# A change to a kernel

A Trainium2 kernel in raw Bass. Each change is traced through the code before it is run; then its result is given, and at the end why.

## The inputs

From the reference program:

~~~python
kernel_name = 'mk_rec_standalone_d1_rec_r8_23d28b'
_drawn_inputs = setup_inputs
def setup_inputs(seed: int=0):
    np.random.seed(seed)
    _w = jnp.asarray
    def _rec_inputs():
        import jax
        import jax.numpy as jnp
        _rk = jax.random.key(seed)
        r_inputs = -0.000611745 + 1.00059 * jax.random.normal(jax.random.fold_in(_rk, 1), (2048, 39, 16), jnp.float32)
        return r_inputs
    r_inputs = _rec_inputs()
    def _L0_rec_setup():
        import jax, jax.numpy as jnp
        import numpy as np
        B, M, K = (512, 39, 16)
        CIN_LAYERS = [128, 128, 128]
        key = jax.random.key(seed)
        ks = jax.random.split(key, 8)
        inputs = jax.random.normal(ks[0], (B, M, K), jnp.float32)
        params = {}
        h = M
        for i, f in enumerate(CIN_LAYERS):
            params[f'W{i}'] = jax.random.normal(ks[1 + 2 * i], (h * M, f), jnp.float32) * 0.05
            params[f'b{i}'] = jnp.zeros((f,), jnp.float32)
            h = f // 2
        out_size = sum((f // 2 for f in CIN_LAYERS))
        params['W_lin'] = jax.random.normal(ks[7], (out_size, 1), jnp.float32) * 0.05
        return {'inputs': inputs, **params}
    _L0_rec_all = _L0_rec_setup()
    _L0_rec_in = {k: v for k, v in _L0_rec_all.items() if k in ('W0', 'b0', 'W1', 'b1', 'W2', 'b2', 'W_lin')}
    del _L0_rec_all
    return {'r_inputs': r_inputs, 'L0_rec_W0': _L0_rec_in['W0'], 'L0_rec_b0': _L0_rec_in['b0'], 'L0_rec_W1': _L0_rec_in['W1'], 'L0_rec_b1': _L0_rec_in['b1'], 'L0_rec_W2': _L0_rec_in['W2'], 'L0_rec_b2': _L0_rec_in['b2'], 'L0_rec_W_lin': _L0_rec_in['W_lin']}
def setup_inputs(seed=0):
    import zlib
    import numpy as np
    out = dict(_drawn_inputs(seed))
    spreads = {'L0_rec_b0': (0.0, 0.1), 'L0_rec_b1': (0.0, 0.1), 'L0_rec_b2': (0.0, 0.458)}
    factors = {}
    for name, (base, spread) in spreads.items():
        noise = np.random.default_rng([zlib.crc32(name.encode()), seed]).standard_normal(out[name].shape)
        drawn = base * np.exp(spread * noise) if base else spread * noise
        out[name] = jnp.asarray(drawn.astype(out[name].dtype))
    for name, factor in factors.items():
        out[name] = (out[name] * factor).astype(out[name].dtype)
    return out
~~~

## The kernel

This version passes the check below.

~~~python
from contextlib import ExitStack
import concourse.bass as bass
from concourse import mybir
F32 = mybir.dt.float32
ALU = mybir.AluOpType
ACT = mybir.ActivationFunctionType
P = 128
QUAD = 32
BANK = 512
def cin_kernel(nc, x, w0, w0_mirror, w1, w2, b0, b1, b2, w_lin, out, dims):
    BATCH, M, K, F = dims
    HALF = F // 2
    NBLK = x.shape[0]
    NB = x.shape[2]
    BB = NB // K
    D = (M + 1) // 2
    DPC = P // M
    C0 = (D - 2) // DPC
    IC = M - QUAD
    ROWS0 = [DPC * M + (IC if c < 2 else 0) for c in range(C0)]
    QPT = P // QUAD
    T = M // QPT
    T2, T1 = T, T + 1
    CHUNKS = [(0, t) for t in range(T)] + [(0, T2)] + [(1, t) for t in range(T)] + [(0, T1)]
    CH = len(CHUNKS)
    ORDER = [CH - 1] + list(range(CH - 1))
    RUNS = [(0, 1), (1, 1), (2, 2), (4, 2), (6, 2), (8, 2), (10, 1), (11, 1), (12, 2), (14, 2), (16, 2), (18, 2)]
    RUN_OF = [n for n, (_, w) in enumerate(RUNS) for _ in range(w)]
    NR = len(RUNS)
    X0_GROUPS = [(0, 1), (1, 2), (2, 4), (4, C0)]
    XB_GROUPS = [(0, 1), (1, 3), (3, 5), (5, T)]
    NH = NB // BANK
    RING = 10
    U = 2
    assert NH == 2 and 2 * CH % RING == 0 and NBLK % U == 0 and HALF == 2 * QUAD and M == QPT * T + 3
    assert D == DPC * C0 + 2 and DPC * M + IC <= P
    STEPS = NBLK // U
    ROT_LOADS = [DPC + 1, DPC + 1, DPC, DPC]
    BC_T1, BC_T2 = len(XB_GROUPS), len(XB_GROUPS) + 1
    BC_LOADS = [QPT] * len(XB_GROUPS) + [1, 2]
    SMALL = 7
    ON_CHIP = range(2, C0)
    WRAP = M + DPC * C0 - 1
    W0_FIRST = (2, 4)
    W0_REST = [(0, 2), (4, C0 + 1)]
    W1_PARTS = [(CH - 1, CH), (0, 5), (5, CH - 1)]
    ORDER_FIRST = [CH - 1, *range(5), *range(T + 2, T + 6), T + 1, T, 5, 6, T + 6, T + 7, 7, 8, T + 8, T + 9]
    GATHERS = 1 + len(ON_CHIP)
    TAIL_RUNS, TAIL = 8, 12
    LAST = NBLK - 1
    assert BATCH == P // QUAD * BANK
    with ExitStack() as ctx:
        def sb(name, shape):
            return ctx.enter_context(nc.sbuf_tensor(name, shape, F32))
        def ps(name, shape):
            return ctx.enter_context(nc.psum_tensor(name, shape, F32))
        def sem(name):
            return ctx.enter_context(nc.semaphore(name))
        w0_sb = sb("w0_sb", [P, C0 + 1, F])
        w1_sb = sb("w1_sb", [P, CH, F])
        w2_sb = sb("w2_sb", [P, CH, HALF])
        bias = sb("bias", [P, 3])
        wl_col = sb("wl_col", [P, 2])
        ones = sb("ones", [P, QUAD])
        x_rep = sb("x_rep", [P, NB])
        x_rot = sb("x_rot", [P, C0, NB])
        x_seed = sb("x_seed", [P, NB])
        x_rep_s = sb("x_rep_s", [P, BANK])
        x_rot_s = sb("x_rot_s", [P, BANK])
        x_bc = sb("x_bc", [P, U, T + 2, NB])
        prev = [[sb(f"prev{l}{a}", [P, NB]) for a in range(2)] for l in (1, 2)]
        prod = sb("prod", [P, RING, NB])
        w0m_sb = prod[:, RING - 1, 0:(C0 + 1) * F].rearrange("p (c f) -> p c f", f=F)
        x_all = prod[:, 0, :]
        distance = prod[:, 1, 0:GATHERS * DPC * M]
        one_hot = prod[:, 2, 0:GATHERS * DPC * M].rearrange("p (n j) -> p n j", n=GATHERS)
        res01 = [sb("res01", [P, NB]), x_seed]
        res2 = sb("res2", [P, BANK])
        sum01 = sb("sum01", [P, BB])
        sum2 = sb("sum2", [P, BB])
        pool = sb("pool", [P, BATCH])
        left2 = sb("left2", [P, NB])
        y_sb = x_seed[:, 0:BANK]
        acc0 = ps("acc0", [P, NH, BANK])
        acc1 = ps("acc1", [P, NH, BANK])
        acc2 = ps("acc2", [P, U, BANK])
        acc_y = ps("acc_y", [P, BANK])
        spare = acc2
        w0_loaded = sem("w0_loaded")
        w0_first_loaded = sem("w0_first_loaded")
        w0_cleared = sem("w0_cleared")
        w0_ready = sem("w0_ready")
        w1_loaded = [sem(f"w1_loaded{n}") for n in range(len(W1_PARTS))]
        x_all_loaded = sem("x_all_loaded")
        distance_ready = sem("distance_ready")
        one_hot_ready = sem("one_hot_ready")
        rep_made = sem("rep_made")
        rep_copied = sem("rep_copied")
        rot_made = sem("rot_made")
        w2_loaded = sem("w2_loaded")
        small_loaded = sem("small_loaded")
        ones_ready = sem("ones_ready")
        split_loaded = sem("split_loaded")
        pairs_asked = sem("pairs_asked")
        rep_loaded = sem("rep_loaded")
        seed_cleared = sem("seed_cleared")
        seed_loaded = sem("seed_loaded")
        seed_spread = sem("seed_spread")
        rot_loaded = [sem(f"rot_loaded{g}") for g in range(len(X0_GROUPS))]
        bc_loaded = [[sem(f"bc_loaded{u}{g}") for g in range(len(XB_GROUPS) + 2)]
                     for u in range(U)]
        prod0_ready = sem("prod0_ready")
        prod_ready = sem("prod_ready")
        chunk_used = sem("chunk_used")
        split_used = sem("split_used")
        left_asked = sem("left_asked")
        acc0_full = sem("acc0_full")
        acc2_full = sem("acc2_full")
        prev_ready = [sem(f"prev{l}_ready") for l in (1, 2)]
        res01_ready = sem("res01_ready")
        res2_ready = sem("res2_ready")
        res2_cleared = sem("res2_cleared")
        sum01_ready = sem("sum01_ready")
        sum2_ready = sem("sum2_ready")
        pooled01 = sem("pooled01")
        pooled2 = sem("pooled2")
        y_ready = sem("y_ready")
        y_copied = sem("y_copied")
        y_stored = sem("y_stored")
        block = ctx.enter_context(nc.Block())
        @block.sync
        def _(sp):
            def rows_of(i, first, ap, col=0):
                base = x[i, first:first + 1, col:NB]
                return bass.AP(tensor=base.tensor, offset=base.offset, ap=ap)
            def load_split(i):
                for h in range(NH):
                    rows = slice(HALF * h, HALF * h + HALF)
                    src = rows_of(i, IC, [[NB, QUAD], [0, 2], [1, BANK]], BANK * h)
                    sp.dma_start(x_rep_s[rows, :], src).then_inc(split_loaded, 16)
                    src = rows_of(i, IC + D - 2, [[NB, QUAD], [NB, 2], [1, BANK]], BANK * h)
                    sp.dma_start(x_rot_s[rows, :], src).then_inc(split_loaded, 16)
            def load_rot(i, g):
                c0, c1 = X0_GROUPS[g]
                for d in range(DPC):
                    src = rows_of(i, DPC * c0 + d, [[NB, M], [DPC * NB, c1 - c0], [1, NB]])
                    sp.dma_start(x_rot[M * d:M * d + M, c0:c1, :], src).then_inc(rot_loaded[g], 16)
                if g < 2:
                    src = x[i, D - 2 + g:D - 2 + g + IC, :]
                    sp.dma_start(x_rot[DPC * M:DPC * M + IC, g, :], src).then_inc(rot_loaded[g], 16)
            def load_pairs(i):
                for r, n in ((0, 48), (48, 48), (96, ROWS0[0] - 96)):
                    sp.dma_start(x_rep[r:r + n, :], x[i, r % M:r % M + n, :]).then_inc(rep_loaded, 16)
                for g in range(len(X0_GROUPS)):
                    load_rot(i, g)
            def load_bc(i, u):
                for g, (t0, t1) in enumerate(XB_GROUPS):
                    for q in range(QPT):
                        src = rows_of(i, QPT * t0 + q, [[0, QUAD], [QPT * NB, t1 - t0], [1, NB]])
                        sp.dma_start(x_bc[QUAD * q:QUAD * q + QUAD, u, t0:t1, :], src).then_inc(bc_loaded[u][g], 16)
                for q in range(2):
                    src = rows_of(i, QPT * T + q, [[0, HALF], [1, NB]])
                    sp.dma_start(x_bc[HALF * q:HALF * q + HALF, u, T2, :], src).then_inc(bc_loaded[u][BC_T2], 16)
                src = rows_of(i, M - 1, [[0, P], [1, NB]])
                sp.dma_start(x_bc[:, u, T1, :], src).then_inc(bc_loaded[u][BC_T1], 16)
            for g in range(2):
                for r0, r1 in ((0, 48), (48, WRAP)):
                    sp.dma_start(x_all[HALF * g + r0:HALF * g + r1, :], x[0, r0:r1, :]).then_inc(x_all_loaded, 16)
            c = slice(*W0_FIRST)
            sp.dma_start(w0_sb[:, c, :], w0[:, c, :]).then_inc(w0_first_loaded, 16)
            sp.dma_start(w0m_sb[:, c, :], w0_mirror[:, c, :]).then_inc(w0_first_loaded, 16)
            for c0, c1 in W0_REST:
                sp.dma_start(w0_sb[:, c0:c1, :], w0[:, c0:c1, :]).then_inc(w0_loaded, 16)
                sp.dma_start(w0m_sb[:, c0:c1, :], w0_mirror[:, c0:c1, :]).then_inc(w0_loaded, 16)
            sp.dma_start(x_rep[DPC * M:DPC * M + IC, :], x[0, 0:IC, :]).then_inc(rep_loaded, 16)
            for g in range(2):
                load_rot(0, g)
            load_split(0)
            for n, (c0, c1) in enumerate(W1_PARTS):
                sp.dma_start(w1_sb[:, c0:c1, :], w1[:, c0:c1, :]).then_inc(w1_loaded[n], 16)
            sp.dma_start(w2_sb[:], w2).then_inc(w2_loaded, 16)
            sp.wait_ge(acc0_full, 1)
            load_split(1)
            load_pairs(1)
            load_bc(1, 1)
            sp.wait_ge(split_used, 2)
            load_split(2)
            sp.wait_ge(acc0_full, 2)
            load_pairs(2)
            sp.wait_ge(prod_ready, 2 * NR)
            load_bc(2, 0)
            sp.wait_ge(split_used, 3)
            load_split(3)
            sp.wait_ge(acc0_full, 3)
            load_pairs(3)
            sp.wait_ge(prod_ready, 4 * NR)
            load_bc(3, 1)
            with sp.Fori(1, STEPS - 1) as j:
                for u in range(U):
                    i = j * U + u
                    sp.wait_ge(split_used, i + 2)
                    load_split(i + 2)
                    sp.wait_ge(acc0_full, i + 2)
                    sp.sem_inc(pairs_asked, 1)
                    load_pairs(i + 2)
                    sp.wait_ge(prod_ready, i * (2 * NR) + 2 * NR)
                    load_bc(i + 2, u)
            sp.wait_ge(y_copied, 1)
            y_rows = x_seed[0:P - QUAD + 1:QUAD, 0:BANK]
            sp.dma_start(out, y_rows).then_inc(y_stored, 16)
            sp.wait_ge(y_stored, 16)
        @block.vector
        def _(dve):
            def seed(t):
                rows = ((0, HALF, T), (HALF, P, T + 1)) if t == T2 else ((0, P, T + 2 if t == T1 else t),)
                for r0, r1, row in rows:
                    nc.vector.stream_shuffle(x_bc[r0:r1, 0, t, :], x_seed[r0:r1, :],
                                             [row] * QUAD).then_inc(seed_spread, 1)
            def product_split(i):
                dve.wait_ge(split_loaded, i * (32 * NH) + 32 * NH)
                nc.vector.tensor_tensor(x_rot_s[:], x_rot_s[:], x_rep_s[:], ALU.mult).then_inc(prod0_ready, 1)
            def product0(c, rot):
                nc.vector.tensor_tensor(x_rot[0:ROWS0[c], c, :], rot, x_rep[0:ROWS0[c], :],
                                        ALU.mult).then_inc(prod0_ready, 1)
            def product0_made(n, rot):
                dve.wait_ge(rot_made, n + 1)
                product0(ON_CHIP[n], rot[0:DPC * M, :, :].rearrange("p h n -> p (h n)"))
            def products0(i):
                dve.wait_ge(rep_loaded, i * (16 * 3) + 16)
                for g, (c0, c1) in enumerate(X0_GROUPS):
                    before = 1 if g < 2 else 0
                    dve.wait_ge(rot_loaded[g], i * (16 * ROT_LOADS[g]) + before * (16 * ROT_LOADS[g]))
                    for c in range(c0, c1):
                        product0(c, x_rot[0:ROWS0[c], c, :])
            def product(layer, n, u, phase=0, order=ORDER):
                pos, w = RUNS[n]
                a, t = CHUNKS[order[pos]]
                s = (phase + pos) % RING
                old, new = prev[layer - 1][a], x_bc[:, u, t, :]
                if layer == 2 and t == T1:
                    k = slice(HALF * u, HALF * u + HALF)
                    mul = nc.vector.tensor_tensor(left2[k, :], old[k, :], new[k, :], ALU.mult)
                elif w == 2:
                    twice = old[:].rearrange("p (o n) -> p o n", o=1).to_broadcast([P, w, NB])
                    mul = nc.vector.tensor_tensor(prod[:, s:s + w, :], twice, x_bc[:, u, t:t + w, :], ALU.mult)
                elif t == T1:
                    for h in range(NH):
                        k, cols = slice(HALF * h, HALF * h + HALF), slice(BANK * h, BANK * h + BANK)
                        mul = nc.vector.tensor_tensor(prod[k, s, cols], old[k, cols], new[k, cols], ALU.mult)
                else:
                    mul = nc.vector.tensor_tensor(prod[:, s, :], old[:], new, ALU.mult)
                mul.then_inc(prod_ready, 1)
            def products1_seeded():
                spread = {0: 1, 1: 2, 2: 4, 3: 6, 7: 8, 8: 10, 10: 12}
                late = {6: (T2,), 7: (5, 6), 9: (7, 8)}
                for n, (pos, w) in enumerate(RUNS):
                    if n in spread:
                        dve.wait_ge(seed_spread, spread[n])
                    if pos in (0, 6):
                        dve.wait_ge(prev_ready[0], 1 if pos == 0 else 2)
                    dve.wait_ge(chunk_used, pos + w)
                    product(1, n, 0, order=ORDER_FIRST)
                    for t in late.get(n, ()):
                        seed(t)
            def products1(i, u, loads, first, phase=0):
                group = {t0: g for g, (t0, _) in enumerate(XB_GROUPS)}
                group[T1], group[T2] = BC_T1, BC_T2
                for n, (pos, w) in enumerate(RUNS):
                    a, t = CHUNKS[ORDER[pos]]
                    if a == 0 and t in group:
                        dve.wait_ge(bc_loaded[u][group[t]], loads * (16 * BC_LOADS[group[t]]))
                    if pos in (0, 11):
                        dve.wait_ge(prev_ready[0], i * 2 + (1 if pos == 0 else 2))
                    dve.wait_ge(chunk_used, first + pos + w)
                    product(1, n, u, phase)
            def products2(i, u, first, part=range(NR)):
                for n in part:
                    pos, w = RUNS[n]
                    if pos in (0, 11):
                        dve.wait_ge(prev_ready[1], i * 2 + (1 if pos == 0 else 2))
                    if pos > 0:
                        dve.wait_ge(chunk_used, first + pos + w)
                    product(2, n, u)
            def channel_sum(total, res):
                return nc.vector.tensor_reduce(total[:], res[:].rearrange("p (k b) -> p b k", b=BB),
                                               mybir.AxisListType.X, ALU.add)
            def channel_sum01(i, a):
                dve.wait_ge(res01_ready, i * 2 + 3)
                dve.wait_ge(pooled01, i + 1)
                channel_sum(sum01, res01[a]).then_inc(sum01_ready, 1)
                dve.wait_ge(sum01_ready, i + 3)
                nc.vector.tensor_scalar(pool[:, bass.ds(i * BB, BB)], sum01[:], wl_col[:, 0:1], None,
                                        ALU.mult).then_inc(pooled01, 1)
            def channel_sum2(i):
                dve.wait_ge(res2_ready, i + 3)
                dve.wait_ge(pooled2, i + 1)
                channel_sum(sum2, res2).then_inc(sum2_ready, 1)
                dve.wait_ge(sum2_ready, i + 2)
                dve.wait_ge(pooled01, i + 2)
                column = pool[:, bass.ds(i * BB, BB)]
                nc.vector.scalar_tensor_tensor(column, sum2[:], wl_col[:, 1:2], column, ALU.mult,
                                               ALU.add).then_inc(pooled2, 1)
            nc.vector.memset(ones[:], 1.0).then_inc(ones_ready, 1)
            nc.vector.memset(res2[:], 0.0).then_inc(res2_cleared, 1)
            dve.sem_inc(sum01_ready, 2)
            dve.sem_inc(sum2_ready, 1)
            dve.sem_inc(pooled01, 1)
            dve.sem_inc(pooled2, 1)
            dve.wait_ge(distance_ready, 2)
            for g in range(2):
                k = slice(HALF * g, HALF * g + HALF)
                nc.vector.tensor_scalar(one_hot[k, :, :].rearrange("p n j -> p (n j)"), distance[k, :],
                                        float(HALF * g), None, ALU.is_equal).then_inc(one_hot_ready, 1)
            dve.wait_ge(w0_first_loaded, 32)
            c = slice(*W0_FIRST)
            nc.vector.tensor_tensor(w0_sb[:, c, :], w0_sb[:, c, :], w0m_sb[:, c, :], ALU.add).then_inc(w0_ready, 1)
            dve.wait_ge(rep_copied, 1)
            product0_made(0, spare)
            product0_made(1, acc1)
            dve.wait_ge(w0_loaded, 64)
            nc.vector.memset(w0m_sb[0:M, 0, :], 0.0).then_inc(w0_cleared, 1)
            dve.wait_ge(w0_cleared, 1)
            for c0, c1 in W0_REST:
                nc.vector.tensor_tensor(w0_sb[:, c0:c1, :], w0_sb[:, c0:c1, :], w0m_sb[:, c0:c1, :],
                                        ALU.add).then_inc(w0_ready, 1)
            product0_made(2, spare)
            dve.wait_ge(seed_loaded, 16 * 2 * QPT)
            seed(T1)
            product0_made(3, acc1)
            dve.wait_ge(rep_loaded, 16)
            for c in range(2):
                dve.wait_ge(rot_loaded[c], 16 * ROT_LOADS[c])
                product0(c, x_rot[0:ROWS0[c], c, :])
            product_split(0)
            for t in range(5):
                seed(t)
            products1_seeded()
            product_split(1)
            products0(1)
            products2(0, 0, CH)
            product_split(2)
            products1(1, 1, 1, 2 * CH)
            products0(2)
            dve.wait_ge(small_loaded, 16 * SMALL)
            channel_sum01(0, 0)
            products2(1, 1, 3 * CH)
            with dve.Fori(1, STEPS - 1) as j:
                for u in range(U):
                    i = j * U + u
                    product_split(i + 1)
                    products1(i, u, j + u, i * (2 * CH))
                    channel_sum2(i - 2)
                    products0(i + 1)
                    channel_sum01(i - 1, 1 - u)
                    products2(i, u, i * (2 * CH) + CH)
            n = (LAST - 1) * (2 * CH)
            product_split(LAST)
            products1(LAST - 1, 0, STEPS - 1, n)
            channel_sum2(LAST - 3)
            products0(LAST)
            channel_sum01(LAST - 2, 1)
            products2(LAST - 1, 0, n + CH, range(TAIL_RUNS))
            products1(LAST, 1, STEPS, n + CH + TAIL, TAIL)
            channel_sum2(LAST - 2)
            products2(LAST - 1, 0, n + 2 * CH, range(TAIL_RUNS, NR))
            channel_sum01(LAST - 1, 0)
            products2(LAST, 1, n + 3 * CH)
            channel_sum2(LAST - 1)
            channel_sum01(LAST, 1)
            channel_sum2(LAST)
            dve.wait_ge(y_ready, 1)
            nc.vector.tensor_copy(y_sb, acc_y[:]).then_inc(y_copied, 1)
        @block.gpsimd
        def _(pool):
            nc.gpsimd.iota(distance[:, 0:DPC * M], [[0, DPC], [-1, M]], base=0, channel_multiplier=1,
                           allow_small_or_imprecise_dtypes=True).then_inc(distance_ready, 1)
            pool.wait_ge(distance_ready, 1)
            nc.gpsimd.iota(distance[:, DPC * M:], [[-DPC, len(ON_CHIP)], [-1, DPC], [-1, M]],
                           base=-DPC * ON_CHIP[0], channel_multiplier=1,
                           allow_small_or_imprecise_dtypes=True).then_inc(distance_ready, 1)
            pool.wait_ge(distance_ready, 2)
            nc.gpsimd.memset(x_seed[:], 0.0).then_inc(seed_cleared, 1)
        @block.tensor
        def _(pe):
            def split(acc, w, rhs, start, stop):
                for h in range(NH):
                    k = slice(HALF * h, HALF * h + HALF)
                    for o in range(2):
                        f = slice(HALF * o, HALF * o + HALF)
                        mm = nc.tensor.matmul(acc[f, h, :], w[k, f], rhs[h], start=start, stop=stop)
                return mm
            def full(acc, w, rhs, start, stop):
                for h in range(NH):
                    mm = nc.tensor.matmul(acc[:, h, :], w, rhs[:, BANK * h:BANK * h + BANK], start=start, stop=stop)
                return mm
            def keep_warm(n):
                for _ in range(n):
                    nc.tensor.matmul(acc_y[:], res2[:, 0:P], res2[:], start=True, stop=True)
            def gather(acc, n):
                for h in range(NH):
                    k = slice(HALF * h, HALF * h + WRAP)
                    mm = nc.tensor.matmul(acc[0:DPC * M, h, :], one_hot[k, n, :], x_all[k, BANK * h:BANK * h + BANK],
                                          start=True, stop=True)
                return mm
            def layer0_first():
                pe.wait_ge(one_hot_ready, 2)
                pe.wait_ge(x_all_loaded, 64)
                gather(acc1, 0).then_inc(rep_made, 1)
                gather(spare, 1).then_inc(rot_made, 1)
                pe.wait_ge(rep_copied, 1)
                gather(acc1, 2).then_inc(rot_made, 1)
                for n, c in enumerate([*ON_CHIP, 0, 1]):
                    pe.wait_ge(w0_ready, 1 if c in range(*W0_FIRST) else 1 + len(W0_REST))
                    pe.wait_ge(prod0_ready, n + 1)
                    full(acc0, w0_sb[0:ROWS0[c], c, :], x_rot[0:ROWS0[c], c, :], n == 0, False)
                    if n < 2:
                        gather([spare, acc1][n], n + 3).then_inc(rot_made, 1)
                pe.wait_ge(prod0_ready, C0 + 1)
                split(acc0, w0_sb[:, C0, :], [x_rot_s[0:HALF, :], x_rot_s[HALF:P, :]],
                      False, True).then_inc(acc0_full, 1)
            def layer0_split(i):
                pe.wait_ge(prod0_ready, i * (C0 + 1) + 1)
                pe.sem_inc(left_asked, 1)
                split(acc0, w0_sb[:, C0, :], [x_rot_s[0:HALF, :], x_rot_s[HALF:P, :]],
                      True, False).then_inc(split_used, 1)
            def layer0(i):
                for c in range(C0):
                    pe.wait_ge(prod0_ready, i * (C0 + 1) + c + 2)
                    k = ROWS0[c]
                    mm = full(acc0, w0_sb[0:k, c, :], x_rot[0:k, c, :], False, c == C0 - 1)
                mm.then_inc(acc0_full, 1)
            def layer1(i, runs, phase=0, ahead=True, order=ORDER, parts=()):
                pe.wait_ge(res01_ready, i * 2 + 1)
                for pos, c in enumerate(order):
                    for n, (c0, c1) in enumerate(parts):
                        if c in range(c0, c1) and not any(k in range(c0, c1) for k in order[:pos]):
                            pe.wait_ge(w1_loaded[n], 16)
                    pe.wait_ge(prod_ready, runs + RUN_OF[pos] + 1)
                    s = (phase + pos) % RING
                    if pos == 0:
                        pe.sem_inc(left_asked, 1)
                        split(acc1, w1_sb[:, c, :], [prod[0:HALF, s, 0:BANK], prod[HALF:P, s, BANK:NB]],
                              True, False).then_inc(chunk_used, 1)
                        if ahead:
                            pe.wait_ge(res01_ready, i * 2 + 2)
                            layer0_split(i + 1)
                    else:
                        full(acc1, w1_sb[:, c, :], prod[:, s, :], False, pos == CH - 1).then_inc(chunk_used, 1)
            def layer2(i, u, runs, part=range(1, CH)):
                if part[0] == 1:
                    pe.wait_ge(res2_ready, i + 1)
                for pos in part:
                    pe.wait_ge(prod_ready, runs + RUN_OF[pos] + 1)
                    for h in range(NH):
                        mm = nc.tensor.matmul(acc2[HALF * h:HALF * h + HALF, u, :], w2_sb[:, ORDER[pos], :],
                                              prod[:, pos % RING, BANK * h:BANK * h + BANK],
                                              start=(pos == 1), stop=False)
                    mm.then_inc(chunk_used, 2 if pos == 1 else 1)
            def layer2_left(blocks=range(U)):
                for u in blocks:
                    k = slice(HALF * u, HALF * u + HALF)
                    for h in range(NH):
                        mm = nc.tensor.matmul(acc2[HALF * h:HALF * h + HALF, u, :], w2_sb[k, CH - 1, :],
                                              left2[k, BANK * h:BANK * h + BANK], start=False, stop=True)
                mm.then_inc(acc2_full, 1)
            pe.sem_inc(chunk_used, RING)
            pe.sem_inc(split_used, 1)
            pe.wait_ge(res2_cleared, 1)
            keep_warm(2)
            layer0_first()
            keep_warm(3)
            layer1(0, 0, ahead=False, order=ORDER_FIRST, parts=W1_PARTS)
            pe.wait_ge(res01_ready, 2)
            layer0_split(1)
            layer0(1)
            pe.wait_ge(w2_loaded, 16)
            layer2(0, 0, NR)
            layer1(1, 2 * NR)
            layer0(2)
            layer2(1, 1, 3 * NR)
            layer2_left()
            with pe.Fori(1, STEPS - 1) as j:
                for u in range(U):
                    i = j * U + u
                    layer1(i, i * (2 * NR))
                    layer0(i + 1)
                    layer2(i, u, i * (2 * NR) + NR)
                layer2_left()
            n = (LAST - 1) * (2 * NR)
            layer1(LAST - 1, n)
            layer0(LAST)
            layer2(LAST - 1, 0, n + NR, range(1, TAIL))
            layer1(LAST, n + NR + TAIL_RUNS, TAIL, ahead=False)
            layer2(LAST - 1, 0, n + 2 * NR, range(TAIL, CH))
            layer2_left([0])
            layer2(LAST, 1, n + 3 * NR)
            layer2_left([1])
            pe.wait_ge(ones_ready, 1)
            pe.wait_ge(pooled2, 1 + NBLK)
            for q in range(P // QUAD):
                mm = nc.tensor.matmul(acc_y[QUAD * q:QUAD * q + QUAD, :], ones[:],
                                      pool[:, BANK * q:BANK * q + BANK], start=True, stop=True)
            mm.then_inc(y_ready, 1)
        @block.scalar
        def _(act):
            def spread(dst, acc, layer):
                src = acc[HALF:P, :, :].rearrange("p h n -> p (h n)")
                for g in range(2):
                    op = nc.scalar.activation(dst[0][HALF * g:HALF * g + HALF, :], src, ACT.Relu,
                                              bias=bias[HALF:P, layer:layer + 1])
                op.then_inc(prev_ready[layer], 1)
                for q in range(QPT):
                    h = HALF + QUAD * ((q + 1) % 2)
                    op = nc.scalar.activation(dst[1][QUAD * q:QUAD * q + QUAD, :],
                                              acc[h:h + QUAD, :, :].rearrange("p h n -> p (h n)"), ACT.Relu,
                                              bias=bias[h:h + QUAD, layer:layer + 1])
                op.then_inc(prev_ready[layer], 1)
            def keep01(acc, layer, a):
                nc.scalar.activation(res01[a][HALF * layer:HALF * layer + HALF, :],
                                     acc[0:HALF, :, :].rearrange("p h n -> p (h n)"), ACT.Relu,
                                     bias=bias[0:HALF, layer:layer + 1]).then_inc(res01_ready, 1)
            def evacuate0(i, a):
                act.wait_ge(acc0_full, i + 1)
                spread(prev[0], acc0, 0)
                act.wait_ge(sum01_ready, i + 1)
                keep01(acc0, 0, a)
            def evacuate1(i, a, used):
                act.wait_ge(chunk_used, used + RING)
                spread(prev[1], acc1, 1)
                keep01(acc1, 1, a)
            def evacuate2(i, u, full):
                act.wait_ge(acc2_full, full)
                act.wait_ge(sum2_ready, i + 1)
                nc.scalar.activation(res2[:], acc2[:, u, :], ACT.Relu, bias=bias[:, 2:3]).then_inc(res2_ready, 1)
            act.wait_ge(res2_cleared, 1)
            nc.scalar.activation(sum2[0:1, 0:1], res2[0:1, 0:1], ACT.Relu)
            act.wait_ge(rep_made, 1)
            nc.scalar.activation(x_rep[0:DPC * M, :], acc1[0:DPC * M, :, :].rearrange("p h n -> p (h n)"),
                                 ACT.Copy).then_inc(rep_copied, 1)
            act.wait_ge(seed_cleared, 1)
            for q in range(QPT):
                base = x[0, q:q + 1, :]
                rows = bass.AP(tensor=base.tensor, offset=base.offset, ap=[[QPT * NB, T], [1, NB]])
                act.dma_start(x_seed[QUAD * q:QUAD * q + T, :], rows).then_inc(seed_loaded, 16)
                act.dma_start(x_seed[QUAD * q + T:QUAD * q + T + 3, :], x[0, QPT * T:M, :]).then_inc(seed_loaded, 16)
            act.dma_start(bias[:, 0:1], b0).then_inc(small_loaded, 16)
            act.dma_start(bias[:, 1:2], b1).then_inc(small_loaded, 16)
            for g in range(2):
                act.dma_start(bias[HALF * g:HALF * g + HALF, 2:3], b2[0:HALF, :]).then_inc(small_loaded, 16)
                act.dma_start(wl_col[HALF * g:HALF * g + HALF, 1:2],
                              w_lin[2 * HALF:3 * HALF, :]).then_inc(small_loaded, 16)
            act.dma_start(wl_col[:, 0:1], w_lin[0:2 * HALF, :]).then_inc(small_loaded, 16)
            act.sem_inc(res01_ready, 1)
            act.sem_inc(res2_ready, 2)
            act.wait_ge(small_loaded, 16 * SMALL)
            evacuate0(0, 0)
            for i in range(U):
                evacuate1(i, i, i * (2 * CH) + CH)
                evacuate0(i + 1, 1 - i)
            with act.Fori(1, STEPS - 1) as j:
                for u in range(U):
                    i = j * U + u
                    evacuate2(i - 2, u, j)
                    evacuate1(i, u, i * (2 * CH) + CH)
                    evacuate0(i + 1, 1 - u)
            n = (LAST - 1) * (2 * CH)
            evacuate2(LAST - 3, 0, STEPS - 1)
            evacuate1(LAST - 1, 0, n + CH)
            evacuate0(LAST, 1)
            evacuate2(LAST - 2, 1, STEPS - 1)
            act.wait_ge(prod_ready, (LAST - 1) * (2 * NR) + 3 * NR)
            evacuate1(LAST, 1, n + 2 * CH + TAIL)
            evacuate2(LAST - 1, 0, STEPS)
            evacuate2(LAST, 1, STEPS + 1)
def kernel(r_inputs, L0_rec_W0, L0_rec_b0, L0_rec_W1, L0_rec_b1, L0_rec_W2, L0_rec_b2, L0_rec_W_lin):
    import numpy as np
    import concourse.bacc as bacc
    from concourse.bass_utils import run_bass_kernel_spmd
    x, W0, W1, W2 = (np.asarray(a) for a in (r_inputs, L0_rec_W0, L0_rec_W1, L0_rec_W2))
    BATCH, M, K = x.shape
    F = W0.shape[1]
    H = F // 2
    BB = 1024 // K
    D = (M + 1) // 2
    xb = x.reshape(BATCH // BB, BB, M, K).transpose(0, 2, 3, 1).reshape(BATCH // BB, M, K * BB)
    xb = np.concatenate([xb, xb[:, 0:D - 1]], axis=1)
    C0, IC = 6, M - 32
    c, p = np.meshgrid(np.arange(C0), np.arange(128), indexing="ij")
    extra = (p >= 3 * M) & (c < 2) & (p < 3 * M + IC)
    d, i = np.where(extra, D - 2 + c, 3 * c + np.minimum(p // M, 2)), p % M
    split = np.arange(128) % 64
    d = np.concatenate([d, D - 2 + split[None] % 2]).T
    i = np.concatenate([i, IC + split[None] // 2]).T
    W0 = W0.reshape(M, M, F)
    w0, w0_mirror = W0[i, (i + d) % M], W0[(i + d) % M, i]
    T = M // 4
    chunks = [(0, t) for t in range(T + 1)] + [(1, t) for t in range(T)] + [(0, T + 1)]
    q, r = np.divmod(np.arange(128), 32)
    h = np.stack([32 * ((q + a) % 2) + r for a, _ in chunks], axis=1)
    m = np.stack([4 * t + q if t < T else 4 * T + q // 2 if t == T else 0 * q + M - 1 for _, t in chunks], axis=1)
    w1, w2 = W1[h * M + m], W2[h * M + m][:, :, 0:H]
    ins = {"x": xb, "w0": w0, "w0_mirror": w0_mirror, "w1": w1, "w2": w2,
           "b0": np.asarray(L0_rec_b0).reshape(F, 1), "b1": np.asarray(L0_rec_b1).reshape(F, 1),
           "b2": np.asarray(L0_rec_b2).reshape(F, 1), "w_lin": np.asarray(L0_rec_W_lin)}
    nc = bacc.Bacc("TRN2", target_bir_lowering=False, num_devices=1, dynamic_dma_scratch_size=1024)
    arrays, args = {}, []
    for name, v in ins.items():
        arrays[name] = np.ascontiguousarray(v)
        args.append(nc.dram_tensor(name, v.shape, mybir.dt.from_np(v.dtype), kind="ExternalInput").ap())
    args.append(nc.dram_tensor("out", (4, BATCH // 4), F32, kind="ExternalOutput").ap())
    cin_kernel(nc, *args, (BATCH, M, K, F))
    r = run_bass_kernel_spmd(nc, [arrays], core_ids=[0])
    return r.results[0]["out"].reshape(BATCH, 1)
~~~

## The check

Each version is built for the chip and then run in the instruction-level simulator with its race detector on. The run must end, and the outputs must be finite and agree with the reference within bounds. A version can fail by a data race, a semaphore race, a deadlock, NaN or inf, wrong values, a read of memory that it has not written, or a refusal by the build. The simulator fills memory that was never written with NaN and refuses most reads of bytes that still belong to an earlier tile. The race detector takes semaphore waits and drains, with what follows from them, as order. Queue order serves between TensorE's matmuls and transposes, except in the row-tile case below; on another engine it does not order a compute instruction's write after an earlier compute instruction's read, whatever the distance. It also counts as data races, when nothing orders them, two engines on one PSUM bank and 32-partition quadrant, reads included; two matmuls from different row tiles of one tiling mode into one bank and quadrant; and two Pool instructions in which different Q7 cores both read or both write the same 16 partitions, the cores being counted from each operand's start partition. A wait on an engine's compute instruction covers its earlier compute instructions. Most reads of SBUF or PSUM bytes last written under another tensor's name are refused, padding included.

## Change 1, to the kernel above

~~~diff
--- before.py
+++ after.py
@@ -39,16 +39,21 @@
     BC_T1, BC_T2 = len(XB_GROUPS), len(XB_GROUPS) + 1
     BC_LOADS = [QPT] * len(XB_GROUPS) + [1, 2]
     SMALL = 7
-    ON_CHIP = range(2, C0)
+    ON_CHIP = range(2, C0 - 1)
+    BY_DMA = [0, 1, C0 - 1]
+    LATE_GROUP = len(X0_GROUPS) - 1
     WRAP = M + DPC * C0 - 1
     W0_FIRST = (2, 4)
     W0_REST = [(0, 2), (4, C0 + 1)]
-    W1_PARTS = [(CH - 1, CH), (0, 5), (5, CH - 1)]
-    ORDER_FIRST = [CH - 1, *range(5), *range(T + 2, T + 6), T + 1, T, 5, 6, T + 6, T + 7, 7, 8, T + 8, T + 9]
+    W1_PARTS = [(0, 5), (5, CH)]
+    SEEDED = 5
+    ORDER_FIRST = [*range(5), *range(T + 1, T + 6), 5, 6, T + 6, T + 7, 7, 8, T + 8, T + 9, T, CH - 1]
+    RUNS_FIRST = [(0, 1), (1, 2), (3, 2), (5, 2), (7, 2), (9, 1), (10, 2), (12, 2), (14, 2), (16, 2), (18, 1), (19, 1)]
+    RUN_OF_FIRST = [n for n, (_, w) in enumerate(RUNS_FIRST) for _ in range(w)]
     GATHERS = 1 + len(ON_CHIP)
     TAIL_RUNS, TAIL = 8, 12
     LAST = NBLK - 1
-    assert BATCH == P // QUAD * BANK
+    assert BATCH == P // QUAD * BANK and len(RUNS_FIRST) == NR
     with ExitStack() as ctx:
         def sb(name, shape):
             return ctx.enter_context(nc.sbuf_tensor(name, shape, F32))
@@ -84,8 +89,9 @@
         acc0 = ps("acc0", [P, NH, BANK])
         acc1 = ps("acc1", [P, NH, BANK])
         acc2 = ps("acc2", [P, U, BANK])
-        acc_y = ps("acc_y", [P, BANK])
-        spare = acc2
+        acc_s = ps("acc_s", [P, NH, BANK])
+        acc_y = acc_s[:, 0, :]
+        made_in = [acc2, acc_s, acc1]
         w0_loaded = sem("w0_loaded")
         w0_first_loaded = sem("w0_first_loaded")
         w0_cleared = sem("w0_cleared")
@@ -111,6 +117,8 @@
                      for u in range(U)]
         prod0_ready = sem("prod0_ready")
         prod_ready = sem("prod_ready")
+        half_ready = sem("half_ready")
+        prev_half = [sem(f"prev_half{h}") for h in range(NH)]
         chunk_used = sem("chunk_used")
         split_used = sem("split_used")
         left_asked = sem("left_asked")
@@ -175,6 +183,9 @@
             sp.dma_start(x_rep[DPC * M:DPC * M + IC, :], x[0, 0:IC, :]).then_inc(rep_loaded, 16)
             for g in range(2):
                 load_rot(0, g)
+            for d in range(DPC):
+                src = x[0, DPC * (C0 - 1) + d:DPC * (C0 - 1) + d + M, :]
+                sp.dma_start(x_rot[M * d:M * d + M, C0 - 1, :], src).then_inc(rot_loaded[LATE_GROUP], 16)
             load_split(0)
             for n, (c0, c1) in enumerate(W1_PARTS):
                 sp.dma_start(w1_sb[:, c0:c1, :], w1[:, c0:c1, :]).then_inc(w1_loaded[n], 16)
@@ -228,12 +239,12 @@
             def products0(i):
                 dve.wait_ge(rep_loaded, i * (16 * 3) + 16)
                 for g, (c0, c1) in enumerate(X0_GROUPS):
-                    before = 1 if g < 2 else 0
+                    before = 1 if g < 2 or g == LATE_GROUP else 0
                     dve.wait_ge(rot_loaded[g], i * (16 * ROT_LOADS[g]) + before * (16 * ROT_LOADS[g]))
                     for c in range(c0, c1):
                         product0(c, x_rot[0:ROWS0[c], c, :])
-            def product(layer, n, u, phase=0, order=ORDER):
-                pos, w = RUNS[n]
+            def product(layer, n, u, phase=0, order=ORDER, runs=RUNS):
+                pos, w = runs[n]
                 a, t = CHUNKS[order[pos]]
                 s = (phase + pos) % RING
                 old, new = prev[layer - 1][a], x_bc[:, u, t, :]
@@ -251,16 +262,24 @@
                     mul = nc.vector.tensor_tensor(prod[:, s, :], old[:], new, ALU.mult)
                 mul.then_inc(prod_ready, 1)
             def products1_seeded():
-                spread = {0: 1, 1: 2, 2: 4, 3: 6, 7: 8, 8: 10, 10: 12}
-                late = {6: (T2,), 7: (5, 6), 9: (7, 8)}
-                for n, (pos, w) in enumerate(RUNS):
+                seeds = {3: (5,), 4: (6,), 6: (7,), 7: (8,), 9: (T2,), 10: (T1,)}
+                spread = {1: 3, 2: 5, 6: 7, 8: 9, 10: 11, 11: 12}
+                for h in range(NH):
+                    cols = slice(BANK * h, BANK * h + BANK)
+                    if h == 0:
+                        dve.wait_ge(seed_spread, 1)
+                    dve.wait_ge(prev_half[h], 1)
+                    nc.vector.tensor_tensor(prod[:, 0, cols], prev[0][0][:, cols], x_bc[:, 0, 0, cols],
+                                            ALU.mult).then_inc([half_ready, prod_ready][h], 1)
+                for n in range(1, NR):
+                    pos, w = RUNS_FIRST[n]
                     if n in spread:
                         dve.wait_ge(seed_spread, spread[n])
-                    if pos in (0, 6):
-                        dve.wait_ge(prev_ready[0], 1 if pos == 0 else 2)
+                    if n == 3:
+                        dve.wait_ge(prev_ready[0], 2)
                     dve.wait_ge(chunk_used, pos + w)
-                    product(1, n, 0, order=ORDER_FIRST)
-                    for t in late.get(n, ()):
+                    product(1, n, 0, order=ORDER_FIRST, runs=RUNS_FIRST)
+                    for t in seeds.get(n, ()):
                         seed(t)
             def products1(i, u, loads, first, phase=0):
                 group = {t0: g for g, (t0, _) in enumerate(XB_GROUPS)}
@@ -315,25 +334,30 @@
             c = slice(*W0_FIRST)
             nc.vector.tensor_tensor(w0_sb[:, c, :], w0_sb[:, c, :], w0m_sb[:, c, :], ALU.add).then_inc(w0_ready, 1)
             dve.wait_ge(rep_copied, 1)
-            product0_made(0, spare)
-            product0_made(1, acc1)
+            for n in range(len(ON_CHIP)):
+                product0_made(n, made_in[n])
             dve.wait_ge(w0_loaded, 64)
             nc.vector.memset(w0m_sb[0:M, 0, :], 0.0).then_inc(w0_cleared, 1)
             dve.wait_ge(w0_cleared, 1)
             for c0, c1 in W0_REST:
                 nc.vector.tensor_tensor(w0_sb[:, c0:c1, :], w0_sb[:, c0:c1, :], w0m_sb[:, c0:c1, :],
                                         ALU.add).then_inc(w0_ready, 1)
-            product0_made(2, spare)
-            dve.wait_ge(seed_loaded, 16 * 2 * QPT)
-            seed(T1)
-            product0_made(3, acc1)
             dve.wait_ge(rep_loaded, 16)
             for c in range(2):
                 dve.wait_ge(rot_loaded[c], 16 * ROT_LOADS[c])
                 product0(c, x_rot[0:ROWS0[c], c, :])
+            dve.wait_ge(rot_loaded[LATE_GROUP], 16 * DPC)
+            product0(C0 - 1, x_rot[0:ROWS0[C0 - 1], C0 - 1, :])
             product_split(0)
-            for t in range(5):
+            dve.wait_ge(seed_loaded, 16 * 2 * QPT)
+            for t in range(SEEDED):
                 seed(t)
+            dve.wait_ge(small_loaded, 16 * SMALL)
+            dve.wait_ge(acc0_full, 1)
+            for g in range(2):
+                op = nc.vector.tensor_scalar(prev[0][0][HALF * g:HALF * g + HALF, BANK:NB], acc0[HALF:P, 1, :],
+                                             bias[HALF:P, 0:1], 0.0, ALU.add, ALU.max)
+            op.then_inc(prev_half[1], 1)
             products1_seeded()
             product_split(1)
             products0(1)
@@ -341,7 +365,6 @@
             product_split(2)
             products1(1, 1, 1, 2 * CH)
             products0(2)
-            dve.wait_ge(small_loaded, 16 * SMALL)
             channel_sum01(0, 0)
             products2(1, 1, 3 * CH)
             with dve.Fori(1, STEPS - 1) as j:
@@ -393,9 +416,9 @@
                 for h in range(NH):
                     mm = nc.tensor.matmul(acc[:, h, :], w, rhs[:, BANK * h:BANK * h + BANK], start=start, stop=stop)
                 return mm
-            def keep_warm(n):
+            def keep_warm(n, cols=BANK):
                 for _ in range(n):
-                    nc.tensor.matmul(acc_y[:], res2[:, 0:P], res2[:], start=True, stop=True)
+                    nc.tensor.matmul(acc_y[:, 0:cols], res2[:, 0:P], res2[:, 0:cols], start=True, stop=True)
             def gather(acc, n):
                 for h in range(NH):
                     k = slice(HALF * h, HALF * h + WRAP)
@@ -406,15 +429,14 @@
                 pe.wait_ge(one_hot_ready, 2)
                 pe.wait_ge(x_all_loaded, 64)
                 gather(acc1, 0).then_inc(rep_made, 1)
-                gather(spare, 1).then_inc(rot_made, 1)
-                pe.wait_ge(rep_copied, 1)
-                gather(acc1, 2).then_inc(rot_made, 1)
-                for n, c in enumerate([*ON_CHIP, 0, 1]):
+                for n in range(len(ON_CHIP)):
+                    if n == len(ON_CHIP) - 1:
+                        pe.wait_ge(rep_copied, 1)
+                    gather(made_in[n], n + 1).then_inc(rot_made, 1)
+                for n, c in enumerate([*ON_CHIP, *BY_DMA]):
                     pe.wait_ge(w0_ready, 1 if c in range(*W0_FIRST) else 1 + len(W0_REST))
                     pe.wait_ge(prod0_ready, n + 1)
                     full(acc0, w0_sb[0:ROWS0[c], c, :], x_rot[0:ROWS0[c], c, :], n == 0, False)
-                    if n < 2:
-                        gather([spare, acc1][n], n + 3).then_inc(rot_made, 1)
                 pe.wait_ge(prod0_ready, C0 + 1)
                 split(acc0, w0_sb[:, C0, :], [x_rot_s[0:HALF, :], x_rot_s[HALF:P, :]],
                       False, True).then_inc(acc0_full, 1)
@@ -429,12 +451,30 @@
                     k = ROWS0[c]
                     mm = full(acc0, w0_sb[0:k, c, :], x_rot[0:k, c, :], False, c == C0 - 1)
                 mm.then_inc(acc0_full, 1)
-            def layer1(i, runs, phase=0, ahead=True, order=ORDER, parts=()):
+            def layer1_first():
+                pe.wait_ge(res01_ready, 1)
+                pe.wait_ge(w1_loaded[0], 16)
+                pe.wait_ge(half_ready, 1)
+                c = ORDER_FIRST[0]
+                nc.tensor.matmul(acc1[:, 0, :], w1_sb[:, c, :], prod[:, 0, 0:BANK], start=True, stop=False)
+                pe.wait_ge(prod_ready, 1)
+                nc.tensor.matmul(acc1[:, 1, :], w1_sb[:, c, :], prod[:, 0, BANK:NB], start=True,
+                                 stop=False).then_inc(chunk_used, 1)
+                for pos in range(1, CH):
+                    c = ORDER_FIRST[pos]
+                    if c == W1_PARTS[1][0] or pos == SEEDED:
+                        pe.wait_ge(w1_loaded[1], 16)
+                    pe.wait_ge(prod_ready, RUN_OF_FIRST[pos] + 1)
+                    s = pos % RING
+                    if pos < CH - 1:
+                        full(acc1, w1_sb[:, c, :], prod[:, s, :], False, False).then_inc(chunk_used, 1)
+                    else:
+                        pe.sem_inc(left_asked, 1)
+                        split(acc1, w1_sb[:, c, :], [prod[0:HALF, s, 0:BANK], prod[HALF:P, s, BANK:NB]],
+                              False, True).then_inc(chunk_used, 1)
+            def layer1(i, runs, phase=0, ahead=True):
                 pe.wait_ge(res01_ready, i * 2 + 1)
-                for pos, c in enumerate(order):
-                    for n, (c0, c1) in enumerate(parts):
-                        if c in range(c0, c1) and not any(k in range(c0, c1) for k in order[:pos]):
-                            pe.wait_ge(w1_loaded[n], 16)
+                for pos, c in enumerate(ORDER):
                     pe.wait_ge(prod_ready, runs + RUN_OF[pos] + 1)
                     s = (phase + pos) % RING
                     if pos == 0:
@@ -467,9 +507,10 @@
             pe.sem_inc(split_used, 1)
             pe.wait_ge(res2_cleared, 1)
             keep_warm(2)
+            keep_warm(1, BANK // 2)
             layer0_first()
-            keep_warm(3)
-            layer1(0, 0, ahead=False, order=ORDER_FIRST, parts=W1_PARTS)
+            keep_warm(1)
+            layer1_first()
             pe.wait_ge(res01_ready, 2)
             layer0_split(1)
             layer0(1)
@@ -509,6 +550,8 @@
                     op = nc.scalar.activation(dst[0][HALF * g:HALF * g + HALF, :], src, ACT.Relu,
                                               bias=bias[HALF:P, layer:layer + 1])
                 op.then_inc(prev_ready[layer], 1)
+                spread_turned(dst, acc, layer)
+            def spread_turned(dst, acc, layer):
                 for q in range(QPT):
                     h = HALF + QUAD * ((q + 1) % 2)
                     op = nc.scalar.activation(dst[1][QUAD * q:QUAD * q + QUAD, :],
@@ -524,6 +567,17 @@
                 spread(prev[0], acc0, 0)
                 act.wait_ge(sum01_ready, i + 1)
                 keep01(acc0, 0, a)
+            def evacuate0_first():
+                act.wait_ge(acc0_full, 1)
+                for g in range(2):
+                    op = nc.scalar.activation(prev[0][0][HALF * g:HALF * g + HALF, 0:BANK], acc0[HALF:P, 0, :],
+                                              ACT.Relu, bias=bias[HALF:P, 0:1])
+                op.then_inc(prev_half[0], 1)
+                act.sem_inc(prev_ready[0], 1)
+                act.wait_ge(prev_half[1], 1)
+                spread_turned(prev[0], acc0, 0)
+                act.wait_ge(sum01_ready, 1)
+                keep01(acc0, 0, 0)
             def evacuate1(i, a, used):
                 act.wait_ge(chunk_used, used + RING)
                 spread(prev[1], acc1, 1)
@@ -534,15 +588,15 @@
                 nc.scalar.activation(res2[:], acc2[:, u, :], ACT.Relu, bias=bias[:, 2:3]).then_inc(res2_ready, 1)
             act.wait_ge(res2_cleared, 1)
             nc.scalar.activation(sum2[0:1, 0:1], res2[0:1, 0:1], ACT.Relu)
-            act.wait_ge(rep_made, 1)
-            nc.scalar.activation(x_rep[0:DPC * M, :], acc1[0:DPC * M, :, :].rearrange("p h n -> p (h n)"),
-                                 ACT.Copy).then_inc(rep_copied, 1)
             act.wait_ge(seed_cleared, 1)
             for q in range(QPT):
                 base = x[0, q:q + 1, :]
                 rows = bass.AP(tensor=base.tensor, offset=base.offset, ap=[[QPT * NB, T], [1, NB]])
                 act.dma_start(x_seed[QUAD * q:QUAD * q + T, :], rows).then_inc(seed_loaded, 16)
                 act.dma_start(x_seed[QUAD * q + T:QUAD * q + T + 3, :], x[0, QPT * T:M, :]).then_inc(seed_loaded, 16)
+            act.wait_ge(rep_made, 1)
+            nc.scalar.activation(x_rep[0:DPC * M, :], acc1[0:DPC * M, :, :].rearrange("p h n -> p (h n)"),
+                                 ACT.Copy).then_inc(rep_copied, 1)
             act.dma_start(bias[:, 0:1], b0).then_inc(small_loaded, 16)
             act.dma_start(bias[:, 1:2], b1).then_inc(small_loaded, 16)
             for g in range(2):
@@ -553,7 +607,7 @@
             act.sem_inc(res01_ready, 1)
             act.sem_inc(res2_ready, 2)
             act.wait_ge(small_loaded, 16 * SMALL)
-            evacuate0(0, 0)
+            evacuate0_first()
             for i in range(U):
                 evacuate1(i, i, i * (2 * CH) + CH)
                 evacuate0(i + 1, 1 - i)
~~~

### Trace

1. Hunks in order.
- Constants: `ON_CHIP` becomes 2,3,4; `BY_DMA` 0,1,5; `LATE_GROUP` 3; two `W1_PARTS`; new `ORDER_FIRST`, `RUNS_FIRST`, `RUN_OF_FIRST`.
- PSUM: `acc_y` becomes bank 0 of new `acc_s`; `made_in = [acc2, acc_s, acc1]`.
- Semaphores: `half_ready`, `prev_half[0..1]`.
- SP: three loads of `x_rot` chunk 5 for block 0.
- `products0`: wait count of group 3. `product`: a `runs` argument.
- `products1_seeded`: first product split by bank halves, seeds rescheduled.
- DVE start: gathers consumed in one loop, chunk 5 product, relu of half of acc0.
- PE: `keep_warm` width, `layer0_first`, new `layer1_first`, `layer1` stripped.
- ACT: `spread_turned`, `evacuate0_first`, seed DMAs ahead of the `x_rep` copy.

2. Shapes. M=39, NB=1024, D=20, DPC=3, C0=6, IC=7, T=9, CH=20, NBLK=32, NR=12. PSUM is 4 tensors of 2 banks, 8 in all, which is exactly the 8 banks the Trainium skill's PSUM page gives. SBUF gains no tensor. `GATHERS`=4, so distance and one_hot are 468 columns within 1024. The second iota writes 3*3*39=351 columns from 117, ending at 468.

3. `ORDER_FIRST` is 0-4, 10-14, 5, 6, 15, 16, 7, 8, 17, 18, 9, 19: 20 distinct chunks. `RUNS_FIRST` covers 1+2+2+2+2+1+2+2+2+2+1+1=20 positions in 12 runs, satisfying the assert. Each two-wide run is two neighbouring t of one a: (1,0),(1,1) at 5; (1,2),(1,3) at 7; (0,5),(0,6) at 10; (1,5),(1,6) at 12. None straddles slot 9, since position 9 is alone. Products and matmuls both use `pos % RING`, so the slots match.

4. Chunk 5 by DMA. The source rows are 15+d to 15+d+39, at most 56 of the 58 present, and `load_rot` for group 3 gives its second chunk the same start, 12+d+3. Three DMAs give 48; DVE waits `16 * DPC`=48. In `products0(1)` the wait is 48+48=96. Could increments of block 1 satisfy the first wait? `load_pairs(1)` is issued after `acc0_full` 1, which follows that wait through `prod0_ready` 6 and PE. Group 2 keeps `before`=0, and chunk 4 is now the only group-3 chunk not loaded for block 0; `product0_made(2, acc1)` writes it whole for its 117 rows.

5. Layer 0 counts. DVE increments `prod0_ready` for 2,3,4, then 0,1, then 5, then the split: 7. PE walks `[*ON_CHIP, *BY_DMA]` in the same order with n+1 and ends at `C0 + 1`=7. The weights: c=2,3 wait `w0_ready` 1, the others 3; DVE raises it to 3 after the third made product without waiting on later PE work. No cycle.

6. Gather buffers. `gather(acc1, 0)` is copied by ACT; gather 1 goes to acc2, gather 2 to acc_s, and `pe.wait_ge(rep_copied, 1)` precedes gather 3 into acc1. DVE reads each after `rot_made` n+1. Does the later `keep_warm(1)` overwrite acc_s bank 0 while DVE reads it? It follows PE's wait for `prod0_ready` 7, which covers the DVE read. `keep_warm` also precedes the gathers, on PE alone; both start with `start=True`.

7. ACT's move. The seed DMAs now come before `act.wait_ge(rep_made, 1)`, needing only `seed_cleared`, which Pool raises after its own iotas. PE waits for `rep_copied`, Pool waits on nobody else, so ACT arrives.

8. Removed wait: `small_loaded` in DVE before `channel_sum01(0, 0)`. It now stands earlier on DVE, before the relu that reads bias, and still precedes the reads of `wl_col`. The seeds' `seed_loaded` 128 wait stands before `seed(0)`.

9. The shared evacuation of acc0. DVE reads `acc0[HALF:P, 1, :]` (bank 1) after `acc0_full`; ACT reads `acc0[HALF:P, 0, :]` (bank 0). Do they collide when ACT reads both banks in `spread_turned`? `act.wait_ge(prev_half[1], 1)` comes first, raised on DVE's second half. The DVE operation has one PSUM tensor input, an SBUF pointer scalar on the same partitions 64-127, an immediate 0.0, and fp32 output in SBUF: legal, and add then max equals Relu with bias. PE's next write into acc0, `layer0_split(1)`, waits `res01_ready` 2, from `keep01` after that.

10. `prev_ready[0]`: ACT's `sem_inc` gives 1 and the turned spread gives 2. The `sem_inc` is a sequencer instruction and could fire before the activation ends, so who trusts value 1? Run 0 waits on `prev_half[h]` instead, and run 3 waits for 2, needing the engine's increment. Block 1 waits for 3, as before. The third increment follows `acc0_full` 2, hence after DVE's wait.

11. First product. Half 0 waits `seed_spread` 1 and `prev_half[0]`; half 1 waits `prev_half[1]`, which also orders DVE's own read after its write. `half_ready` and `prod_ready` rise once each; PE reads columns 0:512 after the former, 512:1024 after the latter. `prod_ready` totals 12 and `chunk_used` 20, so `evacuate1`'s 30 holds. The aliases x_all, distance, one_hot and w0m live in prod slots 0, 1, 2 and 9. Their readers finish before `acc0_full` (DVE's adds through `w0_ready`), which DVE has waited for; the old trivial `chunk_used` 1 wait guarded nothing more.

12. Seeds. Five at start: 5. Run 1 waits 3, run 2 waits 5. Seed 5 after run 3, seed 6 after run 4: 7, as run 6 waits. Seeds 7 and 8 after runs 6 and 7: 9, as run 8 waits. T2 adds two: 11, run 10. T1: 12, run 11. Runs 3-5, 7 and 9 use t already waited for. x_seed is next written by `keep01` into `res01[1]` after `acc0_full` 2, which follows `prod_ready` 12 on PE.

13. `layer1_first`. Position 0 opens both banks with start=True. Positions 0-4 use weights 0-4 from part 0; position 5 waits part 1, covering 5-19. `RUN_OF_FIRST[19]+1`=12. The closing split writes bank 0 from rows 0-63 and bank 1 from rows 64-127, so its two row tiles never share a bank; it accumulates on bits already set. The T1 product writes exactly those half-rows of slot 9. Ring reuse at position 10 waits `chunk_used` 12, proving slots 0 and 1 consumed, the unsignalled half-matmul included since it precedes on PE.

14. Weighing. The riskiest new access is the split read of acc0 by ACT and DVE; disjoint banks and `act.wait_ge(prev_half[1], 1)` close it. No count or alias was left open, so the forecast is a pass, the remaining doubt being builder details of slicing `acc_y` as a view.

Verdict before the run: it passes the check (chance of passing: 90 in 100).

### Result

The version passed the check. It also gave the right result on a Trainium2 chip.

## Why change 1 passed

A near version failed with a data race:

~~~text
PsumBankConflict: PSUM bank conflict (core 0): Activation READ(acc0) and the earlier DVE READ(acc0) both use PSUM bank 0, partitions 64-95, and nothing orders them: the earlier instruction is DVE instruction #21 and engine Activation is only synchronized with DVE instructions through #15.
[cut]
~~~

From that version to this one:

~~~diff
--- before.py
+++ after.py
@@ -119,6 +119,5 @@
         prod_ready = sem("prod_ready")
         half_ready = sem("half_ready")
-        low_ready = [sem(f"low_ready{h}") for h in range(NH)]
-        high_ready = sem("high_ready")
+        prev_half = [sem(f"prev_half{h}") for h in range(NH)]
         chunk_used = sem("chunk_used")
         split_used = sem("split_used")
@@ -268,6 +267,7 @@
                 for h in range(NH):
                     cols = slice(BANK * h, BANK * h + BANK)
-                    dve.wait_ge(low_ready[h], 1)
-                    dve.wait_ge(high_ready, h + 1)
+                    if h == 0:
+                        dve.wait_ge(seed_spread, 1)
+                    dve.wait_ge(prev_half[h], 1)
                     nc.vector.tensor_tensor(prod[:, 0, cols], prev[0][0][:, cols], x_bc[:, 0, 0, cols],
                                             ALU.mult).then_inc([half_ready, prod_ready][h], 1)
@@ -355,6 +355,8 @@
             dve.wait_ge(small_loaded, 16 * SMALL)
             dve.wait_ge(acc0_full, 1)
-            nc.vector.tensor_scalar(prev[0][0][HALF:P, 0:BANK], acc0[HALF:P, 0, :], bias[HALF:P, 0:1], 0.0,
-                                    ALU.add, ALU.max).then_inc(high_ready, 1)
+            for g in range(2):
+                op = nc.vector.tensor_scalar(prev[0][0][HALF * g:HALF * g + HALF, BANK:NB], acc0[HALF:P, 1, :],
+                                             bias[HALF:P, 0:1], 0.0, ALU.add, ALU.max)
+            op.then_inc(prev_half[1], 1)
             products1_seeded()
             product_split(1)
@@ -568,10 +570,10 @@
             def evacuate0_first():
                 act.wait_ge(acc0_full, 1)
-                for h in range(NH):
-                    nc.scalar.activation(prev[0][0][0:HALF, BANK * h:BANK * h + BANK], acc0[HALF:P, h, :], ACT.Relu,
-                                         bias=bias[HALF:P, 0:1]).then_inc(low_ready[h], 1)
-                nc.scalar.activation(prev[0][0][HALF:P, BANK:NB], acc0[HALF:P, 1, :], ACT.Relu,
-                                     bias=bias[HALF:P, 0:1]).then_inc(high_ready, 1)
+                for g in range(2):
+                    op = nc.scalar.activation(prev[0][0][HALF * g:HALF * g + HALF, 0:BANK], acc0[HALF:P, 0, :],
+                                              ACT.Relu, bias=bias[HALF:P, 0:1])
+                op.then_inc(prev_half[0], 1)
                 act.sem_inc(prev_ready[0], 1)
+                act.wait_ge(prev_half[1], 1)
                 spread_turned(prev[0], acc0, 0)
                 act.wait_ge(sum01_ready, 1)
~~~

The riskiest place is the first evacuation of `acc0`, now shared by ACT and DVE. Both start on `acc0_full` and nothing orders one behind the other, so their banks must differ. DVE reads `acc0[HALF:P, 1, :]` and ACT reads `acc0[HALF:P, 0, :]`. ACT's later reads in `spread_turned` cover both banks, and `act.wait_ge(prev_half[1], 1)` puts them after both DVE reads.

In the near version DVE read `acc0[HALF:P, 0, :]`, while ACT's loop over h also began with bank 0 of the same rows. ACT had no wait on that DVE read. The message says so: both reads use bank 0, partitions 64-95, and ACT is synchronized with DVE only through #15, while the read is #21. The ACT side is likely the h = 0 activation in that loop. Two changes repair it: the split by bank instead of by destination half, and the added wait.

The rule is in the check's text and the message: two engines on one PSUM bank and quadrant need an order, reads included. The Trainium skill's PSUM page agrees, having measured ScalarE-read with VectorE-read raising `PSUM_COLLISION`. The near version on a chip: not run.

The trace in hindsight. The forecast was right. Step 9 decided it: it asked whether ACT's reads of both banks collide with DVE's read, and closed it with `act.wait_ge(prev_half[1], 1)`, the line the near version lacked.

Step 7 is false in "needing only `seed_cleared`": ACT first waits `act.wait_ge(res2_cleared, 1)`. DVE raises that at its start with no wait before it, so the conclusion stands.

The recounted numbers hold: 468 gather columns, `prod0_ready` 7, `rot_loaded` 48 then 96, `prod_ready` 12, `chunk_used` 30, `seed_spread` 12. The result settles step 14's doubt about slicing `acc_y` as a view. No step rested on left-out lines.

To carry over. When an evacuation of PSUM is divided between ScalarE and VectorE, check that the two start on different banks or quadrants, reads included, and that a wait stands before either engine goes on to the other's bank.
